# A change to a kernel

A Trainium2 kernel in raw Bass. Each change is traced through the code before it is run; then its result is given, and at the end why.

## The inputs

From the reference program:

~~~python
kernel_name = 'mk_gnn_resnorm_d4_gnn_r16_0c8bf1'
~~~

The reference program's inputs, by name, type and shape:

~~~text
x: float32 [6250, 256]
src: int32 [106250]
dst: int32 [106250]
edge_weight: float32 [106250]
L0_gnn_weight: float32 [256, 256]
L0_gnn_attn_l: float32 [4, 64]
L0_gnn_attn_r: float32 [4, 64]
L1_gnn_W: float32 [256, 256]
L2_gnn_W1: float32 [256, 256]
L2_gnn_b1: float32 [256]
L2_gnn_W2: float32 [256, 256]
L2_gnn_b2: float32 [256]
L3_gnn_W: float32 [256, 256]
~~~

## The kernel

This version passes the check below. Parts that the changes do not touch are left out, as marked.

~~~python
from contextlib import ExitStack
import concourse.bass as bass
from concourse import mybir
F32 = mybir.dt.float32
F32R = mybir.dt.float32r
BF16 = mybir.dt.bfloat16
I32 = mybir.dt.int32
U32 = mybir.dt.uint32
ALU = mybir.AluOpType
ACT = mybir.ActivationFunctionType
AX = mybir.AxisListType
N, D, E = 6250, 256, 106250
P = 128
NBK = 49
LAST = N - (NBK - 1) * P
EC = 831
ETAIL = E - (P - 1) * EC
NC = 18
# ... lines 19 to 22 left out
NPOS = NPR + 1
# ... lines 24 to 26 left out
NDW = max(ND.values())
NBW = NBK - NDW
# ... lines 29 to 31 left out
PW = {b: i for i, b in enumerate([*range(NBW, NBK), *D1])}
NC1 = 13
PERM, FIRST_PAIR, LAST_PAIR = 9, 6, 6
NM1, HOT_AHEAD = 7, 4
# ... lines 36 to 40 left out
NG, NM, NX = 7, 4, 4
# ... lines 42 to 46 left out
NDEG = (EC + 7) // 8
# ... lines 48 to 59 left out
NCOL, NOWN = 25, 4
TAIL4 = 8
NG4, NM4, NR4 = 7, 3, 3
SELF = NCOL + NOWN
# ... lines 64 to 69 stand in the diff
HEAD = (0, 1, 2, 5, 6, 3, 4)
HEAD_BLOCKS = [PB_ * i + j for i in HEAD for j in range(PB_)]
HEAD_PARTS = [range(0, 4), range(4, PB_)]
NHEAD = 2 * len(HEAD)
class Lane:
    def __init__(self, e):
        self.e, self.past = e, {}
    def wait_ge(self, sem, value):
        if value > self.past.get(sem, 0):
            self.past[sem] = value
            self.e.wait_ge(sem, value)
# ... lines 81 to 86 left out
def follow_first(groups, blocks_before):
    V_, S_, T_ = [], [], []
# ... lines 89 to 96 left out
    def open_(g):
        for i in range(3):
            k = put("soft", g, i)
        S_.append((k + 1, ("exp", g)))
# ... lines 101 to 121 left out
    for at_, b in ready:
# ... lines 123 to 131 left out
def follow_late():
    V_, S_, T_ = [], [], []
# ... lines 134 to 173 left out
    for at_, b in ready:
# ... lines 175 to 198 left out
def first_order():
    turns, products = [], []
# ... lines 201 to 216 left out
def chunks_of(p):
    return (len(GB1) if p == 1 else NB0[p]) * NC
def dense_of(p, k):
    return min(ND[p] * NBK, LEAD[p] + k * (ND[p] * NBK - LEAD[p]) // (chunks_of(p) - SLACK[p]))
def early_units(p, k):
    return min(AHEAD[3], TAIL * max(0, k + 1 - (chunks_of(2) - SLACK[2]))) if p == 2 else 0
def build_order():
    dense = {(2 * d + 1) * NBK // (2 * NDW): NBW + d for d in range(NDW)}
    others = iter(range(NBW))
    return [dense[i] if i in dense else next(others) for i in range(NBK)]
BORDER = build_order()
def pace():
    work = [17.9 if b >= NBW else 14.4 if b in D1 else 11.5 for b in BORDER]
    scale = (chunks_of(1) - FIRST_PAIR - LAST_PAIR) / sum(work)
    return [FIRST_PAIR + sum(work[:i]) * scale for i in range(NBK + 1)]
PACE = pace()
def columns():
    slots = [(2 * NBK + k) % NG for k in range(chunks_of(1))]
    starts = [k for k, s in enumerate(slots) if s in (0, 4) or k == 0]
    return [range(a, b) for a, b in zip(starts, starts[1:] + [chunks_of(1)])]
# ... lines 237 to 240 left out
def spread_units():
    first, last = ([PACE[BORDER.index(b) + n] for b in D1] for n in (0, 1))
    room = min(y - x for x, y in zip(last, first[1:])) - 24
    return [[int(x + 4 + u * room / NBK) for u in range(NBK)] for x in last]
UNITS1 = spread_units()
def complete(p):
    if p == 1:
        return sorted([(NC * (n + 1), b) for n, b in enumerate(GB1)] + [(ks[-1] + 1, b) for ks, b in zip(UNITS1, D1)])
    done = [(NC * (b + 1), b) for b in range(chunks_of(p) // NC)]
    for i in range(NBK - chunks_of(p) // NC):
        done.append((min(k for k in range(chunks_of(p) + 1) if dense_of(p, k) >= NBK * (i + 1)), NB0[p] + i))
    return sorted(done)
ORDER = {0: list(range(NBK)), **{p: [b for _, b in complete(p)] for p in (1, 2, 3)}}
PLACE = {p: {b: i for i, b in enumerate(order)} for p, order in ORDER.items()}
def follow_pass(p):
    V_, S_, T_ = [], [], []
# ... lines 257 to 263 stand in the diff
                k += 1
            S_.append((k, ("relu", b)))
            k += 1
        elif p == 1:
            for at_, name in ((0, "wsum"), (0, "wmask"), (0, "wdeg"), (0, "sum"), (1, "stat"), (2, "aggr"), (3, "vpe"), (5, "newton0"),
                              (6, "newton1"), (7, "newton2"), (8, "newton3"), (9, "nmr"), (9, "d2")):
                if name != "wsum" or b in D1:
                    V_.append((k + at_, (name, b)))
            S_ += [(k + 4, ("root", b)), (k + 10, ("normalize", b))]
            k += 11
        else:
# ... lines 275 to 277 left out
            S_.append((k, ("root", b)))
            k += 1
            for name in ("newton0", "newton1", "newton2", "newton3", "nmr"):
                V_.append((k, (name, b)))
# ... lines 282 to 289 stand in the diff
    return [step for d, step in steps if d == k or (k == end and d >= end)]
def pair_at(b, j):
    return j if j <= b // 2 else j - 1
def last_place(b, pair):
    return max(j for j in range(NPOS) if pair_at(b, j) == pair)
def positions_of(b):
    return [j for j in range(NPOS) if b >= NBW or b in D1 or pair_at(b, j) not in MERGED]
# ... lines 297 to 327 left out
def build_steps():
    V_, S_, T_ = [], [], []
    for i, b in enumerate(BORDER):
# ... lines 331 to 343 left out
        for x, j in enumerate(places):
            at_ = int(PACE[i] + x * (PACE[i + 1] - PACE[i]) / len(places))
# ... lines 346 to 372 left out
def head_steps():
    V_, S_, T_ = [], [], []
    end = chunks_of(3)
    k0 = min(k for k in range(end) if dense_of(3, k) >= ND[3] * NBK) + 2
    there = {b: d + 1 for d, (kind, b) in FOLLOW[3][1] if kind == "table"}
# ... lines 378 to 417 left out
def general(nc, ctx, a, out, XS, TAB, settled):
    sb = lambda n, s, d=F32: ctx.enter_context(nc.sbuf_tensor(n, s, d))
# ... lines 420 to 451 left out
    scale = {1: gd[0], 2: gd[1], 3: gd[1], 4: gd[2]}
    def vector(e):
        n = [0]
        def done(ins, name=None):
# ... lines 456 to 463 left out
        for s_, v in settled():
# ... lines 465 to 481 left out
        def sums(item, key, idx, weighted, take):
            for g, blocks in enumerate(groups):
                step(e.tensor_scalar, gkg[:, :], key[:, :], float(-g * GB * P), None, ALU.add, name=(item, g))
                base, p0 = n[0], pe0[item] + g * (EC + 1) + 1
                with e.Fori(0, EC) as i:
# ... lines 487 to 489 left out
                    e.tensor_copy(gic[:, :], idx[:, bass.ds(i, 1)]).then_inc(s_gv, 1)
                    e.wait_ge(s_gv, i * 4 + (base + 3))
                    if weighted:
                        e.tensor_scalar(gM[:, :], giota[:, :], gkc[:, 0:1], gR[:, 1:2], ALU.is_equal, ALU.mult).then_inc(s_gv, 1)
                    else:
                        e.tensor_scalar(gM[:, :], giota[:, :], gkc[:, 0:1], None, ALU.is_equal).then_inc(s_gv, 1)
# ... lines 496 to 523 left out
        def table(q):
# ... lines 525 to 564 left out
    def tensor(e):
        def turn(src):
# ... lines 567 to 626 left out
        for t_, n_ in ((gki[0], "dst"), (gki[1], "src"), (gw, "edge_weight")):
# ... lines 628 to 631 left out
        for t_, n_ in zip(gW, ("L1_gnn_W", "L2_gnn_W1", "L2_gnn_W2", "L3_gnn_W")):
            dma(t_[:, :, :], a[n_].rearrange("(t p) d -> p t d", p=P), s_gd)
        for t_, n_ in zip(gb, ("L2_gnn_b1", "L2_gnn_b2")):
# ... lines 635 to 646 left out
def program(nc, a, out):
# ... lines 648 to 653 left out
    with ExitStack() as ctx:
# ... lines 655 to 660 left out
        def tiles(stack):
            return lambda n, s, d=F32: stack.enter_context(nc.sbuf_tensor(n, s, d))
        whole = ExitStack()
        sb = tiles(whole)
# ... lines 665 to 669 left out
        d1, d2, d3 = (sb(f"d{i}", [P, NBK]) for i in range(3))
        rstd = rq[4]
        bank = [whole.enter_context(nc.psum_tensor(f"PS{i}", [P, 512], F32)) for i in range(8)]
        PA, PT, PH, PR, PC = bank[0:2], bank[2], bank[3], bank[4], bank[5]
# ... lines 674 to 681 stand in the diff
        cr = [sb(f"cr{i}", [P, PB_, 512], F32R) for i in range(2)]
        br = [sb(f"br{i}", [P, PB_, 512], BF16) for i in range(3)]
        last.close()
        passes = ExitStack()
        sb = tiles(passes)
        H = sb("H", [P, NBK, D])
        rows4 = ExitStack()
        sb = tiles(rows4)
        H4 = sb("H4", [P, NBK, D])
        aw = [sb(f"aw{i}", [P, 7, P]) for i in range(NAW)]
        rows4.close()
        early = ExitStack()
        sb = tiles(early)
        win = sb("win", [P, 3, HC * P], I32)
        fst, rowi = sb("fst", [P, 2], I32), sb("rowi", [P, 1], U32)
# ... lines 697 to 709 left out
        srcN, dstN = sb("srcN", [P, NBK], U32), sb("dstN", [P, NBK], U32)
        cnt = sb("cnt", [P, 2 * NBK])
        off98, pi = sb("off98", [P, 1]), [sb(f"pi{i}", [P, 1], I32) for i in range(3)]
        st98, sti = sb("st98", [P, 1]), sb("sti", [P, 1], U32)
        degI, dkI = sb("degI", [P, NBK]), sb("dkI", [P, NBK])
        keyi = sb("keyi", [P, EC], I32)
        early.close()
        late = ExitStack()
        sb = tiles(late)
# ... lines 719 to 722 left out
        late.close()
        sb = tiles(passes)
# ... lines 725 to 733 left out
        S = sb("S", [P, HC, P], BF16)
# ... lines 735 to 752 left out
        prefix = sb("prefix", [P, NC * NPOS], BF16)
        prefixT = sb("prefixT", [P, NC * NMP], BF16)
        celltop, owntop = sb("celltop", [P, NMP], BF16), sb("owntop", [P, 2 * NMP], BF16)
        counted = [sb(f"counted{i}", [P, len(TG) + 1], BF16) for i in range(2)]
# ... lines 757 to 779 stand in the diff
        R = [sb(f"R{i}", [P, 2 * D], F32R) for i in range(NR - 1)]
        turned2 = ExitStack()
# ... lines 782 to 787 stand in the diff
        degrees_ = ExitStack()
        sb = tiles(degrees_)
        hi, lof = sb("hi", [P, EC], BF16), sb("lof", [P, EC], BF16)
# ... lines 791 to 796 stand in the diff
        iot4 = sb("iot4", [P, P])
        fourth.close()
        sb = tiles(passes)
# ... lines 800 to 814 left out
        heads = lambda t_: t_.rearrange("p (h d) -> p h d", h=4)
# ... lines 816 to 819 left out
        s_io, s_tr, s_xt, s_pj, s_ev = sem("s_io"), sem("s_tr"), sem("s_xt"), sem("s_pj"), sem("s_ev")
        s_mm, s_nt, s_st, s_wn, s_tot = sem("s_mm"), sem("s_nt"), sem("s_st"), sem("s_wn"), sem("s_tot")
        s_rw, s_ng, s_tw = sem("s_rw"), sem("s_ng"), sem("s_tw")
        s_dg, s_ds, s_sqd, s_ex, s_sq, s_nm, s_hid = (sem(n_) for n_ in ("s_dg", "s_ds", "s_sqd", "s_ex", "s_sq", "s_nm", "s_hid"))
# ... lines 824 to 831 left out
        s_t2 = [sem(f"s_t2{i}") for i in range(2)]
        s_t3, s_h3 = [sem(f"s_t3{i}") for i in range(2)], [sem(f"s_h3{i}") for i in range(8)]
        s_dgs, s_sq3, s_bad, s_w4, s_wt = sem("s_dgs"), sem("s_sq3"), sem("s_bad"), sem("s_w4"), sem("s_wt")
# ... lines 835 to 841 left out
        L = {n: sem(f"l_{n}") for n in ("w0", "dst0", "dst1", "row", "atl", "atr", "sN", "sNt", "dN", "dNt", "src", "win",
                                        "W1", "W2", "W3", "W4", "b1", "b2")}
        l_x = [sem(f"l_x{i}") for i in range(9)]
# ... lines 845 to 850 stand in the diff
        def turn_at(p, i):
            return 2 * NBK + (p - 1) * NBK + i
        def turn_of(p, b):
            return TURN0["table", b] if p == 1 else turn_at(p, PLACE[p - 1][b])
        def project_at(p, i):
            return NBK + (p - 1) * NBK + i
        def project_of(p, b):
            return PRODUCT0["table", b] if p == 1 else project_at(p, PLACE[p - 1][b])
        def project_with(n):
# ... lines 860 to 862 left out
            return PRODUCT0["rows", i // 2] if kind == "edge" else PRODUCT0["table", i]
        def places(n):
            return NX0 if n < len(TURNS0) else NX if n < turn_at(3, 0) else NX // 2
        def xT_of(n):
            return (xT0 if n < len(TURNS0) else xT)[n % places(n)]
        def slot_free(w, n):
# ... lines 869 to 871 left out
            elif m < MOFF[2]:
                w.wait_ge(s_mm, m + 1)
            else:
                w.wait_ge(s_v, at["low", m])
        def weighed_before(i):
            return sum(b >= NBW for b in BORDER[:i])
        def counted_before(i):
            return sum(b in D1 for b in BORDER[:i])
        def fills():
            return [(kind, i, m_) for i, b in enumerate(BORDER) for m_ in range(NSG)
                    for kind in (("keep", "keepw") if b >= NBW else ("keep", "keepc") if b in D1 else ("keep",))
# ... lines 883 to 885 left out
        RING = [PB[0], PB[1], PH]
# ... lines 887 to 923 left out
        def rows_there(w, p, b):
            if p == 2:
                w.wait_ge(s_h3[b // 7 if b < NBK - 1 else 7], 16)
            else:
                w.wait_ge(s_ev, project_of(3, b) + 1)
# ... lines 929 to 953 left out
        def closings():
            out = []
            for g in KEPT:
                at_ = behind_group(g) if g else 0
# ... lines 958 to 966 left out
        def vector(e):
# ... lines 968 to 1077 left out
            def soft(g, i):
# ... lines 1079 to 1084 left out
                if i == 0:
                    w.wait_ge(s_ev, PRODUCT0["rows", s7.stop - 1] + 1)
# ... lines 1087 to 1271 left out
            def sums_there(b):
                if b in D1:
                    w.wait_ge(s_u1, NC1 * (D1.index(b) + 1))
                else:
                    w.wait_ge(s_mm, NC * (G1[b] + 1))
            def sums(p, b):
# ... lines 1278 to 1280 left out
                if b < NB0[p]:
                    w.wait_ge(s_mm, MOFF[p] + NC * (b + 1))
# ... lines 1283 to 1285 left out
            def follow(p, step):
# ... lines 1287 to 1307 left out
                elif kind == "own":
                    w.wait_ge(L["b1" if p == 2 else "b2"], 16)
                    rows_there(w, p, b)
                    if i < 3:
                        w.wait_ge(s_tr, turn_at(p + 1, 0))
                    elif p == 2:
                        w.wait_ge(s_tr, turn_at(3, i - 2))
                    else:
                        after(("sum", 3, ORDER[3][i - 3]))
                    done(e.scalar_tensor_tensor(out=hbi, in0=rows_in(p)[:, b, :], scalar=d2[:, sl], in1=(b1[:, :] if p == 2 else b2),
# ... lines 1318 to 1322 left out
                elif kind == "rest":
                    after(("sum", 2, b) if p == 2 else ("bias", b))
                    done(e.scalar_tensor_tensor(out=hbi, in0=PA[b % 2][:, D:2 * D], scalar=d2[:, sl], in1=hbi,
# ... lines 1326 to 1339 left out
                elif kind.startswith("newton"):
                    w.wait_ge(s_sq, NGRP + (0 if p == 1 else NBK) + i + 1)
                    newton(("rstd", p, b), int(kind[6:]), rstd[:, b, 0:wide2], q2[:, b, 0:wide2], [t_[:, b, 0:wide2] for t_ in rq])
# ... lines 1343 to 1345 left out
                                                op0=ALU.mult, op1=ALU.mult), ("nmr", p, b))
                else:
                    done(e.tensor_tensor(d2[:, sl], rstd[:, b, 1:2], dk[:, sl], ALU.mult), ("d2", b))
# ... lines 1349 to 1363 stand in the diff
            def degrees(i):
                c0, B = i * 8, big[i % 2]
                g = min(8, EC - c0)
                w.wait_ge(s_dgs, i - 1)
                for q in range(0, g, 2):
                    g2 = min(2, g - q)
                    done(e.tensor_tensor(column_pair(B, q)[:, :, 0:g2], irep2[:, :, 0:g2],
                                         lof[:, c0 + q:c0 + q + g2].unsqueeze(1).to_broadcast([P, P, g2]), ALU.is_equal))
                g2 = 2 - g % 2
                done(e.tensor_tensor(high_pairs(B, g, g2), irep2[:, 0:NBK, 0:g2].unsqueeze(1).to_broadcast([P, g // g2, NBK, g2]),
                                     hi[:, c0:c0 + g].rearrange("p (q g) -> p q g", g=g2).unsqueeze(2).to_broadcast([P, g // g2, NBK, g2]),
                                     ALU.is_equal), ("degS", i))
            twos = lambda t_: t_.rearrange("p c (t v) -> p c t v", v=2)
            def merge(i):
                part_ = lambda q: merging[:, 300 * q:300 * q + 300]
                full = lambda q: part_(q).rearrange("p (g b) -> p g b", b=NBK + 1)
                there, row, mine, t_, both = (full(q) for q in range(5))
# ... lines 1381 to 1390 left out
                if i == 0:
                    w.wait_ge(s_ce, NBK)
                    done(e.tensor_scalar(there, dst_, 0.5, None, ALU.is_ge))
# ... lines 1394 to 1426 left out
            def behind_(step):
# ... lines 1428 to 1432 left out
                if kind == "lanes":
                    w.wait_ge(s_dgs, NDEG)
# ... lines 1435 to 1556 left out
                elif kind == "deg":
# ... lines 1558 to 1560 left out
                    if b < NDEG:
                        degrees(b)
                elif kind == "dinv" and b == 0:
                    w.wait_ge(s_dgs, NDEG)
                    done(e.tensor_scalar(degS[:, :], PR[:, 0:NBK], 1.0, None, ALU.add), "degS")
                elif kind == "dinv" and b == 1:
                    w.wait_ge(s_sq3, 1)
                    for i in range(4):
                        newton("d3n", i, d3[:, :], degS[:, :], [t_[:, :] for t_ in rs])
# ... lines 1570 to 1580 left out
            def low(q):
                b = HEAD_BLOCKS[q]
                i = PLACE[3][b]
                w.wait_ge(s_hi, q + 1)
                w.wait_ge(s_t4[i % 4], 16 * (i // 4 + 1))
                e.tensor_tensor(HH[:, 0, b, :], H[:, b, :], HH[:, 1, b, :].bitcast(F32), ALU.subtract).then_inc(s_lo, 1)
            def aggregate(p):
# ... lines 1588 to 1594 stand in the diff
                    if k + ahead < end:
                        onehot(p, k + ahead)
                    for step in other[k]:
                        behind_(step)
                    for step in due(FOLLOW[p][0], k, end):
                        follow(p, step)
                for step in due(FOLLOW[p][0], end, end):
# ... lines 1602 to 1607 left out
            for k, step in HEAD_STEPS[0]:
                if k >= chunks_of(3):
# ... lines 1610 to 1618 left out
            def close(s):
                ps = bank4(s)
                if s in DENSE4:
                    g = s // 4
                    w.wait_ge(s_e4, NHEAD)
                    w.wait_ge(s_p4, PIECES.index((g, PB_ - 1)) + 1 if g else 0)
                else:
                    w.wait_ge(s_m4, max(u for u, x in enumerate(USES4) if MB0 + x[1] == s) + 1)
                done(e.scalar_tensor_tensor(out=X[:, s, :], in0=ps[:, 0:D], scalar=d3[:, s:s + 1], in1=X[:, s, :],
                                            op0=ALU.mult, op1=ALU.add))
                w.wait_ge(s_v, n[0])
                done(e.scalar_tensor_tensor(out=X[:, s, :], in0=ps[:, D:2 * D], scalar=d3[:, s:s + 1], in1=X[:, s, :],
                                            op0=ALU.mult, op1=ALU.add), ("sum", 4, s))
# ... lines 1632 to 1652 left out
            def low4(n_):
                both = R[n_ % NR4]
# ... lines 1655 to 1671 left out
        def scalar(e):
# ... lines 1673 to 1681 left out
            def turned(i):
# ... lines 1683 to 1685 left out
                e.copy(xT_of(i)[:, :, :].rearrange("p t n -> p (t n)"), turns(i)[:, 0:D]).then_inc(s_xt, 1)
            def rows(b):
                w.wait_ge(s_pj, PRODUCT0["rows", b] + 1)
                e.copy(H[:, b, :], PB[b % 2][:, 0:D])
                e.copy(alb[:, b, :], PB[b % 2][:, D:D + 4]).then_inc(s_ev, 1)
            def table(p, b):
                i = PLACE[p - 1][b]
                w.wait_ge(s_pj, project_of(p, b) + 1)
                if p == 1 and b < NRAW:
                    w.wait_ge(s_v, at["mix", b])
                    e.copy(H[:, b, :], projected(p, b)[:, 0:D]).then_inc(s_ev, 1)
# ... lines 1697 to 1700 left out
                elif p == 2:
                    w.wait_ge(s_v, at["d2", b])
                    if i >= 2:
                        w.wait_ge(s_t2[i % 2], 16 * (i // 2))
# ... lines 1705 to 1713 left out
                e.activation(rows_, projected(p, b)[:, 0:D], ACT.Copy, scale=d_[:, b:b + 1]).then_inc(s_ev, 1)
                if p == 4:
                    w.wait_ge(s_ev, project_at(p, i) + 1)
                    w.wait_ge(s_t4[i % 4], 16 * (i // 4))
                    dma(TAB[4][b * P:b * P + rows_of(b), :], H[0:rows_of(b), b, :], s_t4[i % 4])
            def normalize(p, b, name):
                w.wait_ge(s_v, at["nmr", p, name])
                e.activation(X[:, b, :], X[:, b, :], ACT.Identity, bias=nmr[:, b:b + 1], scale=rstd[:, b, 0:1]).then_inc(s_nm, 1)
            def first(step):
# ... lines 1723 to 1734 left out
                elif kind == "scale":
                    w.wait_ge(s_v, at["d1"])
                    w.wait_ge(s_ev, project_of(1, b) + 1)
                    e.activation(H[:, b, :], H[:, b, :], ACT.Copy, scale=d1[:, b:b + 1]).then_inc(s_sc, 1)
# ... lines 1739 to 1742 left out
            def follow(p, step):
                kind, b = step
                if kind == "relu":
                    w.wait_ge(s_v, at["rest", 2, b] if b < NB0[2] else at["sum", 2, b])
                    hbi = hb[PLACE[2][b] % 3][:, :]
# ... lines 1748 to 1754 left out
                elif kind == "turned":
                    turned(turn_of(p + 1, b))
                else:
                    table(p + 1, b)
            for b in range(NBK):
                turned(TURN0["edge", 2 * b])
                turned(TURN0["edge", 2 * b + 1])
                if b >= 1:
                    rows(b - 1)
                if b - 1 in AMONG:
                    table(1, AMONG[b - 1])
                if b in AMONG:
                    turned(turn_of(1, AMONG[b]))
# ... lines 1768 to 1774 left out
            def weight_columns(i):
                w.wait_ge(s_v, at["wn", 5])
                w.wait_ge(s_mm, COLUMNS[i][-1] - NG + 1)
                for ks in runs_of(COLUMNS[i]):
                    slot, _ = gather_of(pass_gather(1, ks[0]))
                    b, c = block_of(1, ks[0]), ks[0] % NC
                    ins = e.copy(Gs[:, slot:slot + len(ks), D], wD[:, b, c:c + len(ks)])
                ins.then_inc(s_wc, 1)
            def weighted_rows(p, k):
# ... lines 1784 to 1793 stand in the diff
                w.wait_ge(s_v, at["own", 3, b])
                w.wait_ge(s_ev, project_of(4, b) + 1)
                e.copy(HH[:, 1, b, :], H[:, b, :]).then_inc(s_hi, 1)
            def behind_(step):
# ... lines 1798 to 1815 left out
                elif step[0] == "cells":
# ... lines 1817 to 1819 left out
                    if i >= 2:
                        w.wait_ge(s_cc, NPOS * counted_before(i - 1))
                        n_ = BATCH0[i - 1] - 1
                        w.wait_ge(s_v, max(at["pairhot", n_], at.get(("weighted", n_), 0)))
                    own = BORDER[i] // 2
                    both = PC[:, 0:2 * NPOS].rearrange("p (q t) -> p q t", t=NPOS)
                    w.wait_ge(s_v, at["most0"])
                    for g0, g1, t0 in merged_columns(own):
                        e.copy(cellsG[:, :, g0:g1, BORDER[i]], both[:, :, t0:t0 + g1 - g0])
                    if own in MERGED:
                        e.copy(ownG[:, :, BORDER[i] - MB0, :], both[:, :, own:own + 2])
# ... lines 1831 to 1875 left out
            def aggregate(p):
                other = behind(p, 1)
                end = chunks_of(p)
                if p == 1:
# ... lines 1880 to 1892 stand in the diff
                    for step in due(FOLLOW[p][1], k, end):
                        follow(p, step)
                for step in due(FOLLOW[p][1], end, end):
# ... lines 1896 to 1900 left out
            e.copy(W4[:, 0, 0:D], PT[:, 0:D])
            e.copy(W4[:, 1, 0:D], PA[1][:, 0:D]).then_inc(s_w4, 1)
            for p in (1, 2, 3):
                aggregate(p)
            for k, step in HEAD_STEPS[1]:
                if k >= chunks_of(3):
# ... lines 1907 to 1922 left out
            def rows4_(n_):
                w.wait_ge(s_g4[n_ % NG4], 16 * (n_ // NG4 + 1))
                w.wait_ge(s_m4, LAST_USE4[n_ - NR4] + 1 if n_ >= NR4 else 0)
                if n_ < NR4:
                    w.wait_ge(s_mm, MOFF[4])
                e.copy(R[n_ % NR4][:, 0:D], G4[:, n_ % NG4, :]).then_inc(s_rw4, 1)
            def last_pass():
                steps = [(PIECE0[j - 1] + 0.8 + (PIECE0[j] - PIECE0[j - 1]) * 0.21 * part_, cast, j, part_) for j in range(1, len(PIECES), 2) for part_ in range(3)]
                steps += [(at_ + 1, finish, f) for f, (at_, _) in enumerate(FINISH4)]
                steps += [(at_, normal, s_) for at_, s_ in NORMAL4]
# ... lines 1933 to 1944 left out
                w = Lane(e)
                for _, do, *x in steps4[-TAIL4:]:
                    do(*x)
# ... lines 1948 to 1954 stand in the diff
                    w.wait_ge(s_ev, project_at(2, NBK))
                pt = turns(i)
                e.transpose(pt[:, 0:P], src[:, 0:P], ident[:, :])
                e.transpose(pt[:, P:2 * P], src[:, P:2 * P], ident[:, :]).then_inc(s_tr, 1)
            def first_rows(b):
                w.wait_ge(s_v, at["wa"])
                d_, s_ = (TURN0["edge", 2 * b + i] for i in range(2))
                w.wait_ge(s_xt, s_ + 1)
                if b >= 2:
                    w.wait_ge(s_ev, PRODUCT0["rows", b - 2] + 1)
                xd, xs, ps = xT_of(d_), xT_of(s_), PB[b % 2]
                e.matmul(ps[:, 0:D + 4], xd[:, 0, :], W0[:, 0, 0:D + 4], start=True, stop=False)
                e.matmul(ps[:, 0:D + 4], xd[:, 1, :], W0[:, 1, 0:D + 4], start=False, stop=False)
                e.matmul(ps[:, D:D + 4], xs[:, 0, :], W0[:, 0, D + 4:D + 8], start=False, stop=False)
                e.matmul(ps[:, D:D + 4], xs[:, 1, :], W0[:, 1, D + 4:D + 8], start=False, stop=True).then_inc(s_pj, 1)
            def multiply(p, b, Wt):
                w.wait_ge(s_xt, turn_of(p, b) + 1)
                if p == 1 and b >= 2:
                    w.wait_ge(s_ev, project_of(p, b - 2) + 1)
# ... lines 1974 to 1980 stand in the diff
                e.matmul(ps, xt[:, 0, :], Wt[:, 0, 0:D], start=True, stop=False)
                e.matmul(ps, xt[:, 1, :], Wt[:, 1, 0:D], start=False, stop=True).then_inc(s_pj, 1)
            def windows(q):
# ... lines 1984 to 1989 left out
                for i, c in enumerate(range(5) if q % 2 == 0 else range(5, HC)):
                    ins = e.transpose((PH, PR)[q % 2][:, i * 98:(i + 1) * 98], src_[:, c * P:(c + 1) * P], ident[0:98, 0:98])
# ... lines 1992 to 2003 left out
            e.transpose(PA[0][:, 0:NBK], dlo[0:NBK, 0:8, :].rearrange("p b c -> p (b c)")[:, 0:P], ident[0:NBK, 0:NBK])
            e.transpose(PA[0][:, 64:64 + NBK], wD[0:NBK, 0:8, :].rearrange("p b c -> p (b c)")[:, 0:P], ident[0:NBK, 0:NBK]).then_inc(s_nt, 1)
            w.wait_ge(s_v, at["cnt"])
            e.matmul(PA[0][0:98, 128:129], cnt[:, :], ones[:, 0:1], start=True, stop=True).then_inc(s_st, 1)
            WT = {1: W1, 2: W2, 3: W3, 4: W4}
            WS = {1: "W1", 2: "W2", 3: "W3"}
            def follow(p, step):
                kind, b = step
                if kind == "turn":
                    if p == 2:
                        w.wait_ge(s_hid, PLACE[2][b] + 1)
                    else:
                        w.wait_ge(*normalized(p, PLACE[p][b]))
# ... lines 2017 to 2023 left out
            for b in range(NBK):
                for i in range(2):
                    slot, arrived = gather_of(2 * b + i)
                    w.wait_ge(s_g[slot], arrived)
# ... lines 2028 to 2047 left out
            def behind_(step):
# ... lines 2049 to 2094 left out
                elif kind == "pair":
                    j = step[2]
                    pair, (n_, q) = pair_at(b, j), BATCH[i, j]
                    ps = half(fill_bank("keep", i, pair // 2), pair)
# ... lines 2099 to 2107 left out
                elif kind == "count":
                    j, d = step[2], D1.index(b)
                    pair, (n_, q) = pair_at(b, j), BATCH[i, j]
                    ps = half(fill_bank("keepc", i, pair // 2), pair)
                    w.wait_ge(s_v, at["pairhot", n_])
                    w.wait_ge(s_ce, i + 1)
                    if j == 0 and d:
                        w.wait_ge(s_ev, project_of(2, D1[d - 1]) + 1)
# ... lines 2116 to 2122 left out
                elif kind == "weigh":
                    j = step[2]
                    pair, (n_, q) = pair_at(b, j), BATCH[i, j]
                    ps = half(fill_bank("keepw", i, pair // 2), pair)
# ... lines 2127 to 2141 left out
            def degrees(n_):
# ... lines 2143 to 2150 left out
                ins.then_inc(s_dgs, 1)
# ... lines 2152 to 2158 left out
            def unit(p, u):
                d, s_ = u // NBK, u % NBK
                b = NB0[p] + d
                ps = PB[d % 2][:, 0:D]
# ... lines 2163 to 2189 left out
            def aggregate(p):
                other = behind(p, 2)
                end = chunks_of(p)
                for k in range(end):
                    b, c = k // NC, k % NC
                    m = MOFF[p] + k
                    ps = PA[b % 2][:, 0:D + 1 if p == 1 else 2 * D]
                    slot, arrived = gather_of(pass_gather(p, k))
# ... lines 2198 to 2203 left out
                    if c == 0 and b >= 2:
                        if p > 1:
                            w.wait_ge(s_v, at["rest", p, b - 2])
                        else:
                            w.wait_ge(s_ev, project_of(2, GB1[b - 2]) + 1)
                    if c == 0 and b < 2 and p == 2:
                        w.wait_ge(s_ev, project_at(2, NBK))
                    if c == 0 and b < 2 and p == 3:
                        last_ = chunks_of(2) // NC - 2
                        w.wait_ge(s_v, at["rest", 2, last_ + (b - last_) % 2])
                    if c == 0 and p == 1 and b < 2:
                        w.wait_ge(s_ev, project_of(1, NBK - 1) + 1)
                        w.wait_ge(s_w4, 1)
                    if p == 1:
                        w.wait_ge(s_wc, 1 + next(i for i, ks in enumerate(COLUMNS) if k in ks))
# ... lines 2219 to 2225 stand in the diff
                        follow(p, step)
                if p < 3:
                    for u in range(early_units(p, end - 1), AHEAD[p + 1]):
                        unit(p + 1, u)
                for step in due(FOLLOW[p][2], end, end):
                    if p == 3 and step == ("turn", ORDER[3][-1]):
# ... lines 2232 to 2240 left out
            w.wait_ge(s_xt, turn_at(2, 0))
            for i in range(2):
                for j in range(2):
                    ins = e.transpose((PT, PA[1])[i][:, j * P:(j + 1) * P], W4r[:, j, i * P:(i + 1) * P], ident[:, :])
# ... lines 2245 to 2249 left out
            def use4(u):
# ... lines 2251 to 2256 left out
                rows_ = HH[:, :, MB0 + s_, :] if c == SELF else R[n_ % NR4][:, :]
# ... lines 2258 to 2284 left out
        def gpsimd(e):
# ... lines 2286 to 2294 left out
            def rows(i):
                slot, _ = gather_of(i)
# ... lines 2297 to 2299 left out
                e.indirect_dma_start(G[slot][:, 0:D], None, a["x"],
                                     bass.IndirectOffsetOnAxis(ap=ids[:, i // 2:i // 2 + 1], axis=0)).then_inc(s_g[slot], 16)
# ... lines 2302 to 2328 left out
            def aggregate(p):
# ... lines 2330 to 2335 left out
                for k in range(chunks_of(p)):
                    slot, _ = gather_of(pass_gather(p, k))
                    slot_free(w, pass_gather(p, k))
                    e.indirect_dma_start(G[slot][:, 0:D], None, TAB[p][0:N, :],
                                         bass.IndirectOffsetOnAxis(ap=idx[:, block_of(p, k), k % NC:k % NC + 1], axis=0)).then_inc(s_g[slot], 16)
# ... lines 2341 to 2356 left out
        def sync(e):
# ... lines 2358 to 2370 left out
            def store(p, b):
                r, i = rows_of(b), PLACE[p - 1][b]
                w.wait_ge(s_ev, project_of(p, b) + 1)
# ... lines 2374 to 2380 left out
            def keep(kind, i, m_):
# ... lines 2382 to 2390 left out
                else:
                    n_ = weighed_before(i) * NSG + m_
                    dma(AW[b - NBW, :, m_ * 512:m_ * 512 + wid], awp[n_ % 3][:, 0:wid], s_wp[n_ % 3])
            def load(p, n_):
# ... lines 2395 to 2400 left out
                if i == NAW - 1:
                    w.wait_ge(s_mm, MOFF[2])
                dma(aw[i % NAW][:, :, :].rearrange("p s d -> p (s d)"),
                    AW[NB0[p] - NBW + n_ // 7, :, (n_ % 7) * 7 * P:(n_ % 7 + 1) * 7 * P], s_la[i % NAW])
# ... lines 2405 to 2409 left out
            def second_bias():
                w.wait_ge(s_t2[0], 16 * ((NBK + 1) // 2))
                w.wait_ge(s_t2[1], 16 * (NBK // 2))
                dma(b2, a["L2_gnn_b2"].rearrange("(o d) -> o d", o=1).to_broadcast([P, D]), L["b2"])
            def loads(p):
# ... lines 2415 to 2421 stand in the diff
                    g = GROUP_OF[b]
                    dma(XS[:, GROUPS[g] * D:GROUPS[g + 1] * D], X[:, group(g), :].rearrange("p b d -> p (b d)"), s_xs)
            blocks_in = lambda r: range(7 * r, min(7 * r + 7, NBK - 1)) if r < 7 else [NBK - 1]
            def rows_back(r, table):
                if r < 7:
                    n_ = len(blocks_in(r))
                    dma(H[:, 7 * r:7 * r + n_, :], table[7 * r * P:(7 * r + n_) * P, :].rearrange("(b p) d -> p b d", p=P), s_h3[r])
                else:
                    dma(H[0:LAST, NBK - 1, :], table[(NBK - 1) * P:N, :], s_h3[r])
            def reload2(r):
                i = max(PLACE[1][b] for b in blocks_in(r))
                w.wait_ge(s_u1, NC1 * len(D1))
                w.wait_ge(s_tb1, 16 * NBK)
                w.wait_ge(s_t2[0], 16 * (i // 2 + 1))
                w.wait_ge(s_t2[1], 16 * ((i + 1) // 2))
                rows_back(r, TAB[2])
            stored = {s_[2]: d for d, s_ in stores(1)}
            free = UNITS1[-1][-1] + 4
            reload_at = [max(free + r * (chunks_of(1) - free) // 6, *(stored[b] + 4 for b in blocks_in(r))) for r in range(6)]
            for _, (do, *args) in by_due(stores(1) + [(d + 1, (keep, *s_)) for d, s_ in BUILD[1] if s_[0] in ("keep", "keepw")]
                                         + [(BUILD[1][-1][0] + 2 if n_ < NAW - 1 else chunks_of(1), s_) for n_, (_, s_) in enumerate(loads(2)[:NAW])]
# ... lines 2443 to 2446 left out
            at_once = [(min(k for k in range(chunks_of(2) + 1) if k == chunks_of(2) or dense_of(2, k) >= 7 * (DN0[3] + n_ - NAW + 1)) + 1, (load, 3, n_)) for n_ in range(7)]
            for _, (do, *args) in by_due(loads(2)[NAW:] + [(6, (sources,)), (10, (second_bias,))] + stores(2) + [(min(d, chunks_of(2) - 1), s_) for d, s_ in at_once]):
# ... lines 2449 to 2457 left out
            for n in range(NHEAD - 4):
                if n in (6, 7):
                    w.wait_ge(s_mm, MOFF[4])
# ... lines 2461 to 2522 left out
~~~

## The check

Each version is built for the chip and then run in the instruction-level simulator with its race detector on. The run must end, and the outputs must be finite and agree with the reference within bounds. A version can fail by a data race, a semaphore race, a deadlock, NaN or inf, wrong values, a read of memory that it has not written, or a refusal by the build. The simulator fills memory that was never written with NaN and refuses most reads of bytes that still belong to an earlier tile.

## Change 1, to the kernel above

~~~diff
--- before.py
+++ after.py
@@ -64,6 +64,9 @@
 CAST_PARTS = [(0, 3), (3, 5), (5, 7)]
 KEYS_AT = 11
 NAW, NR = 4, 3
+RINGS, HOTS = {2: 5, 3: 7}, {2: 8, 3: 10}
+ROWS_BEFORE, HOTS_BEFORE, SUMS_LATER = {2: 3, 3: 4}, {1: HOT_AHEAD, 2: 2, 3: 3}, {2: 3, 3: 4}
+CLOSE_BY = 24
 FILL_C = 1
 TW = 4
 TG = [range(c, min(c + TW, NC)) for c in range(0, NC, TW)]
@@ -257,7 +260,9 @@
     for k, b in complete(p):
         rest = ("rest",) if p > 1 and b < NB0[p] else ("none",)
         if p > 1:
+            room = max(0, (chunks_of(p) - CLOSE_BY - k) // 2)
             V_.append((max(k - 2, 0), ("own", b)))
+            k += min(SUMS_LATER[p], room)
         if p == 2:
             for name in ("sum", *rest):
                 V_.append((k, (name, b)))
@@ -282,8 +287,14 @@
                 k += 1
             S_.append((k, ("normalize", b)))
             k += 1
-        T_ += [(k, ("turn", b)), (k + 2, ("multiply", b))]
-        S_ += [(k + 1, ("turned", b)), (k + 3, ("table", b))]
+        if p == 1:
+            at_ = (0, 1, 2, 3)
+        else:
+            there, back = ROWS_BEFORE[p], SUMS_LATER[p]
+            later = [there, there + back, 2 * there + back, 2 * (there + back)]
+            at_ = [i + min(x, max(0, room - SUMS_LATER[p])) for i, x in enumerate(later)]
+        T_ += [(k + at_[0], ("turn", b)), (k + at_[2], ("multiply", b))]
+        S_ += [(k + at_[1], ("turned", b)), (k + at_[3], ("table", b))]
     return by_due(V_), by_due(S_), by_due(T_)
 FOLLOW = [None] + [follow_pass(p) for p in (1, 2, 3)]
 def due(steps, k, end):
@@ -674,8 +685,8 @@
         PB = [bank[6], bank[7]]
         half = lambda t_, i: t_[:, (i % 2) * D:(i % 2 + 1) * D]
         bank1 = lambda b: PT if b in D1 else PA[G1[b] % 2]
-        turns = lambda i: (PT, PA[1])[i % 2] if i < 3 * NBK else bank1(ORDER[1][i - 3 * NBK]) if i < 4 * NBK else PT
-        projected = lambda p, b: (PH, PA[0])[b % 2] if p == 1 else bank1(b) if p == 2 else PH
+        turns = lambda i: (PT, PA[1])[i % 2] if i < 3 * NBK else bank1(ORDER[1][i - 3 * NBK]) if i < 4 * NBK else half(PT, i)
+        projected = lambda p, b: (PH, PA[0])[b % 2] if p == 1 else bank1(b) if p == 2 else half(PH, PLACE[p - 1][b])
         last = ExitStack()
         sb = tiles(last)
         HH = sb("HH", [P, 2, NBK, D], F32R)
@@ -757,23 +768,40 @@
         fill2 = sb("fill2", [P, FILL_C])
         M_more = [sb(f"M{i}", [P, P]) for i in range(NM, NM1)]
         behind_pieces = sb("behind_pieces", [P, 136])
-        W2 = sb("Wt1", [P, 2, D])
+        second = ExitStack()
+        W2 = tiles(second)("Wt1", [P, 2, D])
+        second.close()
+        R3 = sb("R3", [P, 2 * D], F32R)
         Gs = sb("Gs", [P, NG, D + 1])
         G = [Gs[:, i, :] for i in range(NG)]
         onehots = ExitStack()
         M = [tiles(onehots)(f"M{i}", [P, P]) for i in range(NM)] + M_more
         onehots.close()
         Mr = [sb(f"Mr{i}", [P, P], F32R) for i in range(NM)]
-        idx = sb("idx", [P, NBK, NC], U32)
-        dlo, wD = sb("dlo", [P, NBK, NC]), sb("wD", [P, NBK, NC])
+        def hots_behind(name, dtype):
+            edges = ExitStack()
+            t_ = tiles(edges)(name, [P, NBK, NC], dtype)
+            edges.close()
+            sb(f"{name}_kept", [P, NBW, NC], dtype)
+            Mr.extend([sb(f"Mr{len(Mr) + i}", [P, P], F32R) for i in range(3)])
+            sb(f"{name}_rest", [P, 16])
+            return t_
+        idx = hots_behind("idx", U32)
+        dlo = sb("dlo", [P, NBK, NC])
+        wD = hots_behind("wD", F32)
         iot, ident, ones = sb("iot", [P, P]), sb("ident", [P, P]), sb("ones", [P, P])
         pid = sb("pid", [P, 1])
         base128 = sb("base128", [P, NBK])
         W0 = sb("W0", [P, 2, 264])
         W3 = sb("Wt2", [P, 2, D])
-        tst = sb("tst", [P, 2, D])
+        staged = ExitStack()
+        tst = tiles(staged)("tst", [P, 2, D])
+        staged.close()
+        R4 = sb("R4", [P, 2 * D], F32R)
         W4, W4r = W0, tst
-        b1, b2 = sb("bc0", [P, D]), tst[:, 0, :]
+        b1 = sb("bc0", [P, D])
+        unused = lambda t_: t_[:, NBW:NBK, :].rearrange("p b c -> p (b c)")
+        b2 = unused(dlo)[:, 0:D]
         hb = [sb(f"hb{i}", [P, D]) for i in range(3)]
         atl, atr, wtmp = hb
         xT = [sb(f"xT{i}", [P, 2, P]) for i in range(NX // 2)]
@@ -782,6 +810,7 @@
         xT += [tiles(turned2)(f"xT{i}", [P, 2, P]) for i in range(NX // 2, NX)]
         turned2.close()
         R.append(sb(f"R{NR - 1}", [P, 2 * D], F32R))
+        R += [R3, R4]
         fourth = ExitStack()
         sb = tiles(fourth)
         key4, idx4 = sb("key4", [P, NMP, 2, SELF + 1]), sb("idx4", [P, NMP, 2, NCOL + NOWN], U32)
@@ -791,6 +820,9 @@
         irep2 = sb("irep2", [P, P, 2], BF16)
         big = [sb(f"big{i}", [P, 8 * (P + NBK)], BF16) for i in range(2)]
         degrees_.close()
+        third = ExitStack()
+        R += [tiles(third)(f"R{i}", [P, 2 * D], F32R) for i in range(len(R), RINGS[3])]
+        third.close()
         sb = tiles(fourth)
         G4 = sb("G4", [P, NG4, D])
         Mr4 = [sb(f"Mr4{i}", [P, P], F32R) for i in range(NM4)]
@@ -845,6 +877,15 @@
         def gather_of(n):
             return n % NG, 16 * (n // NG + 1)
         MOFF = {1: 0, 2: chunks_of(1), 3: chunks_of(1) + chunks_of(2), 4: chunks_of(1) + chunks_of(2) + chunks_of(3)}
+        def ring(sizes):
+            used_by, out = {}, {}
+            for p in (2, 3):
+                for k in range(chunks_of(p)):
+                    m, i = MOFF[p] + k, k % sizes[p]
+                    out[m] = i, used_by.get(i, MOFF[2] - 1) + 1
+                    used_by[i] = m
+            return out
+        ROWS_AT, HOTS_AT = ring(RINGS), ring(HOTS)
         block_of = lambda p, k: GB1[k // NC] if p == 1 else k // NC
         def pass_gather(p, k):
             return 2 * NBK + MOFF[p] + k
@@ -1349,15 +1390,17 @@
             def onehot(p, k):
                 m = MOFF[p] + k
                 b, c = block_of(p, k), k % NC
-                w.wait_ge(s_mm, m - (NM1 if p == 1 else NM) + 1)
                 if p == 1:
+                    w.wait_ge(s_mm, m - NM1 + 1)
                     ins = e.tensor_scalar(M[m % NM1][:, :], iot[:, :], dlo[:, b, c:c + 1], None, ALU.is_equal)
                 else:
-                    ins = e.tensor_scalar(Mr[m % NM][:, :], iot[:, :], dlo[:, b, c:c + 1], None, ALU.is_equal)
+                    hot, read = HOTS_AT[m]
+                    w.wait_ge(s_mm, read)
+                    ins = e.tensor_scalar(Mr[hot][:, :], iot[:, :], dlo[:, b, c:c + 1], None, ALU.is_equal)
                 done(ins, ("M", m))
                 if p > 1:
                     slot, _ = gather_of(pass_gather(p, k))
-                    both = R[m % NR]
+                    both = R[ROWS_AT[m][0]]
                     w.wait_ge(s_rw, m - MOFF[2] + 1)
                     done(e.scalar_tensor_tensor(out=both[:, D:2 * D], in0=G[slot][:, 0:D], scalar=wD[:, b, c:c + 1],
                                                 in1=both[:, 0:D].bitcast(F32), op0=ALU.mult, op1=ALU.subtract), ("low", m))
@@ -1588,7 +1631,7 @@
                 other = behind(p, 0)
                 if p == 1:
                     w.wait_ge(s_wn, 6)
-                end, ahead = chunks_of(p), HOT_AHEAD if p == 1 else 1
+                end, ahead = chunks_of(p), HOTS_BEFORE[p]
                 for k in range(ahead):
                     onehot(p, k)
                 for k in range(end):
@@ -1784,10 +1827,15 @@
                 m = MOFF[p] + k
                 slot, arrived = gather_of(pass_gather(p, k))
                 w.wait_ge(s_g[slot], arrived)
-                w.wait_ge(s_mm, m - NR + 1)
-                if m < MOFF[2] + NR:
+                at_, read = ROWS_AT[m]
+                w.wait_ge(s_mm, read)
+                if m == MOFF[2]:
                     w.wait_ge(s_pj, project_at(2, NBK))
-                e.activation(R[m % NR][:, 0:D], G[slot][:, 0:D], ACT.Copy, scale=wD[:, k // NC, k % NC:k % NC + 1]).then_inc(s_rw, 1)
+                    w.wait_ge(s_t2[0], 16 * ((NBK + 1) // 2))
+                    w.wait_ge(s_t2[1], 16 * (NBK // 2))
+                if m == MOFF[3]:
+                    w.wait_ge(s_dgs, NDEG)
+                e.activation(R[at_][:, 0:D], G[slot][:, 0:D], ACT.Copy, scale=wD[:, k // NC, k % NC:k % NC + 1]).then_inc(s_rw, 1)
             def high(q):
                 b = HEAD_BLOCKS[q]
                 w.wait_ge(s_dn, DN0[4])
@@ -1880,13 +1928,13 @@
                     for i in range(2):
                         weight_columns(i)
                 else:
-                    for k in range(2):
+                    for k in range(ROWS_BEFORE[p]):
                         weighted_rows(p, k)
                 for k in range(end):
                     if p == 1 and k in COLUMNS_AT:
                         weight_columns(COLUMNS_AT[k])
-                    if p > 1 and k + 2 < end:
-                        weighted_rows(p, k + 2)
+                    if p > 1 and k + ROWS_BEFORE[p] < end:
+                        weighted_rows(p, k + ROWS_BEFORE[p])
                     for step in other[k]:
                         if step[0] != "deg":
                             behind_(step)
@@ -1948,7 +1996,7 @@
         def tensor(e):
             w = Lane(e)
             def turn(i, src):
-                w.wait_ge(s_xt, i - 1 if i < turn_at(2, 0) else i)
+                w.wait_ge(s_xt, i - 1 if i < turn_at(2, 0) or i > turn_at(3, 0) else i)
                 if i >= turn_at(2, 0):
                     w.wait_ge(s_w4, 1)
                 if i == turn_at(3, 0):
@@ -1974,7 +2022,7 @@
                 elif p == 1:
                     w.wait_ge(s_v, at["wn", 5])
                 elif p > 1:
-                    w.wait_ge(s_ev, project_of(p, b))
+                    w.wait_ge(s_ev, project_of(p, b) - (p > 2 and PLACE[p - 1][b] > 0))
                 if p == 3 and PLACE[2][b] == 0:
                     built(w)
                 xt, ps = xT_of(turn_of(p, b)), projected(p, b)[:, 0:D]
@@ -2219,7 +2267,7 @@
                         w.wait_ge(s_g[slot], arrived)
                         e.matmul(ps, M[m % NM1][:, :], G[slot][:, 0:D + 1], start=c == 0, stop=c == NC - 1).then_inc(s_mm, 1)
                     else:
-                        e.matmul(ps, Mr[m % NM][:, :], R[m % NR][:, :], start=c == 0, stop=c == NC - 1).then_inc(s_mm, 1)
+                        e.matmul(ps, Mr[HOTS_AT[m][0]][:, :], R[ROWS_AT[m][0]][:, :], start=c == 0, stop=c == NC - 1).then_inc(s_mm, 1)
                     for step in other[k]:
                         behind_(step)
                     for step in due(FOLLOW[p][2], k, end):
@@ -2415,7 +2463,7 @@
                 free = lambda u: min(k for k in range(chunks_of(p) + 1) if dense_of(p, k) >= u)
                 return [(free(max(0, 7 * (n_ - NAW + 1))), (load, p, n_)) for n_ in range(ND[p] * 7)]
             def stores(p):
-                return [(d + 1, (store, p + 1, s_[1])) for d, s_ in FOLLOW[p][1] if s_[0] == "table"]
+                return [(d + 1 + (ROWS_BEFORE[p] if p > 1 else 0), (store, p + 1, s_[1])) for d, s_ in FOLLOW[p][1] if s_[0] == "table"]
             for b in range(NBK):
                 store(1, b)
                 if b + 1 in GROUPS:
~~~

### Trace

1. The hunks, in order.
 - Constants RINGS, HOTS, ROWS_BEFORE, HOTS_BEFORE, SUMS_LATER and CLOSE_BY.
 - `follow_pass` delays sum, rest, turn, turned, multiply and table for p 2 and 3.
 - `turns` and `projected` use halves of PT and PH for the last two passes.
 - R3 lies over Wt1, R4 over tst, Mr4..6 over the idx tail, Mr7..9 over the wD tail, and b2 moves into the dlo tail.
 - R5 and R6 lie over the degree tiles.
 - `ring` yields ROWS_AT and HOTS_AT.
 - `onehot`, `weighted_rows` and the PE matmul index by these, with new waits on s_mm, s_t2 and s_dgs.
 - The lookahead changes: one-hots 2 and 3, rows 3 and 4.
 - The PE waits on s_xt and s_ev loosen by one. `stores` moves later.

2. Ring sizes. R starts with NR-1 = 2 tiles, gets R2 by `R.append`, then R3 and R4: 5 for pass 2. `third` adds range(5, 7): 7 for pass 3. Mr has 4, then 3 and 3: 10. The list in `extend` is built before the append, so the names are Mr4..6 and Mr7..9. Indices k % 5, 7, 8 and 10 are all in range, and names do not repeat.

3. Ring reuse. Pass 2, k=0: slot 0, read = MOFF[2]. k=5: slot 0, read = MOFF[2]+1, so the matmul of k=0 is complete. In pass 3 `used_by` keeps the last reader of each slot across the change of size. Slots never used give MOFF[2]. Vector's write to the low half waits `s_rw >= m-MOFF[2]+1`, after Scalar's wait. PE's matmul consumes after low m, and low m follows M m on the Vector count. Ordered.

4. R3 over Wt1. W2's last reader is the last product of table 2. Scalar waits `s_pj >= project_at(2, NBK)` at m == MOFF[2], before any R write of the pass; later m follow on the same strict FIFO queue. R4 over tst: W4r is read by the W4 transposes, and Scalar copies their result before `aggregate(1)`. b2 has left tst. Nothing else printed reads tst in passes 2 and 3.

5. Mr4..9 over idx and wD. Do gathers or weights still read the tail? Pass 1 gathers precede their matmuls, and the first writes wait s_mm >= MOFF[2]. `weight_columns` likewise feeds those matmuls. Passes 2 and 3 read blocks b < NB0[p]; the tail starts at NBW = NBK - max(ND). This is safe if ND[2] and ND[3] are equal; their values are left out. Size: kept + 384 + 16 words must cover 882, so NBW >= 27 suffices; that constant is also left out.

6. b2 over the dlo tail: 256 words. `second_bias` waits for all TAB[2] stores on s_t2. Each follows a table, hence a sum, hence the matmuls and their one-hots, so pass 1 reads of dlo are over. Vector waits `L["b2"]` before `own` of pass 3.

7. R5 and R6 over hi, lof, irep2 and big. `w.wait_ge(s_dgs, NDEG)` at m == MOFF[3] means PE finished every degree product, and these depend on Vector's comparisons. Would Scalar wait for ever? Only if degree steps lay inside pass 3. Their pass is in left-out lines; table 4 early in pass 3 needs d3, which needs s_dgs NDEG, so they come early. G4 shares the bytes later, but its gathers read TAB[4] with all rows, and the last table 4 needs the last sum, hence every pass 3 matmul. Closed by data.

8. Progress. Scalar iteration u issues row u+3 in pass 2, which needs matmul u-2. A turn falls at relu + there, a turned at +there+back+1, a multiply at +2*there+back+2, a table at +2*(there+back)+3: offsets 3, 7, 11, 15. Each consumer's iteration is not before its producer's. Vector's one-hot k+2 needs row k+2, issued at Scalar iteration k-1. In pass 3, one-hot k+3 needs row k+3, also issued at k-1, and row u+4 needs matmul u-3. No cycle.

9. hb reuse. `own` i waits s_tr for turn i-3. A turn sits about 9 after its completion B, and needs one-hots issued by Vector iteration B+7. own i sits at B_i - 2, so B_i must exceed B_(i-3) by about 9. Sparse blocks finish every 18 chunks and dense ones are spread, so three completions span about 18 or more. It clears.

10. Order of steps. The delay is min(3, room) plus min(x, room-3). Room falls one per two chunks, and the two parts do not shrink together, so due times do not reorder blocks. At the end room is 0 and the offsets are the old 0, 1, 2, 3. s_xt, s_pj and s_ev stay in PLACE order. PA reuse at block b waits for rest b-2, now 3 or 4 chunks later against 18 available.

11. Halves of PT. Turn i waits s_xt >= i-1, so turned i-2 is done and its own half is free. turned i-1 may still read the other half. In pass 2, with completions over about 7 apart, PE's earlier matmul needed a row queued behind that turned, which orders them. When a dense and a sparse block finish close together, this does not hold: PE may write one half of PT while Scalar reads the other. The bytes are disjoint, but the Trainium skill states that two engines on one bank and quadrant collide even at disjoint columns.

12. Halves of PH. multiply i waits `project_of - 1`, so table i-2 is done and its half is free; table i-1 may read the other half. This is the same bank-level exposure. A start in one half clears bits of a finished group only, which harms no sum. The first product, PLACE 0, keeps the full wait, as does turn_at(3, 0).

13. xT has two places from turn_at(3, 0). turned i must follow multiply i-2; the wait line of `turned` is left out.

14. `stores` come later on sync. Each waits s_ev for its own table. Loads behind a store are delayed only until that table, which does not need a later load.

15. Weighing. Byte-level reuse is closed everywhere printed. The riskiest access is the half-bank overlap of PT and PH: it is not certain on every schedule and touches disjoint bytes, and the half's own reuse is closed by s_xt >= i-1 and s_ev >= project-1. Next is the idx tail, closed by s_mm >= MOFF[2] if the dense counts agree. The forecast is a pass, with a bank conflict as the chief alternative.

Verdict before the run: it passes the check (chance of passing: 62 in 100).

### Result

The version failed with a data race.

~~~text
PsumBankConflict: PSUM bank conflict (core 0): PE WRITE(PS2) and the earlier Activation READ(PS2) both use PSUM bank 2, partitions 0-31, and nothing orders them: the earlier instruction is Activation instruction #2864 and engine PE is only synchronized with Activation instructions through #2861.
Prior Instruction I-26912 : ACT TensorCopy wait:S[s_tr]>=201 out=[dt.float32@xT0_set:[[256, 128], [1, 256]]] in=[dt.float32@PS2_set:[[512, 128], [1, 256]]]  update:S[s_xt]++1
Current Instruction I-44933 :  PE Matmult wait:S[s_hid]>=6 out=[dt.float32@PS2_set+256:[[512, 128], [1, 128]]] in=[dt.float32@ident_set:[[128, 128], [1, 128]], dt.float32@hb2_set:[[256, 128], [1, 128]]] start_tensor_calc=True stop_tensor_calc=True is_transpose=True tile_size=(128, 128) tile_position=(0, 0) 
~~~

## Trying a fix

Step 11 found it, step 12 its twin on PH. `s_hid>=6` is turn 201, writing PS2+256 behind only `s_xt >= 200`; turned 200, reader after `s_tr>=201`, still reads PS2's other half. Repair needs both full waits, with due times spaced so Activation can reach each awaited copy.

~~~diff
--- before.py
+++ after.py
@@ -258,4 +258,5 @@
 def follow_pass(p):
     V_, S_, T_ = [], [], []
+    turned_by = made_by = 0
     for k, b in complete(p):
         rest = ("rest",) if p > 1 and b < NB0[p] else ("none",)
@@ -294,4 +295,7 @@
             later = [there, there + back, 2 * there + back, 2 * (there + back)]
             at_ = [i + min(x, max(0, room - SUMS_LATER[p])) for i, x in enumerate(later)]
+            held = max(0, turned_by - k - at_[0], made_by - k - at_[2])
+            at_ = [x + held for x in at_]
+            turned_by, made_by = k + at_[1], k + at_[3]
         T_ += [(k + at_[0], ("turn", b)), (k + at_[2], ("multiply", b))]
         S_ += [(k + at_[1], ("turned", b)), (k + at_[3], ("table", b))]
@@ -1997,5 +2001,5 @@
             w = Lane(e)
             def turn(i, src):
-                w.wait_ge(s_xt, i - 1 if i < turn_at(2, 0) or i > turn_at(3, 0) else i)
+                w.wait_ge(s_xt, i - 1 if i < turn_at(2, 0) else i)
                 if i >= turn_at(2, 0):
                     w.wait_ge(s_w4, 1)
@@ -2023,5 +2027,5 @@
                     w.wait_ge(s_v, at["wn", 5])
                 elif p > 1:
-                    w.wait_ge(s_ev, project_of(p, b) - (p > 2 and PLACE[p - 1][b] > 0))
+                    w.wait_ge(s_ev, project_of(p, b))
                 if p == 3 and PLACE[2][b] == 0:
                     built(w)
~~~

`s_xt >= i` and `s_ev >= project_of(p, b)` order every PE write to PT and PH after the previous Activation read. Without spacing, close completions could deadlock: the awaited copy lies behind rows needing later matmuls. `held` removes that and delays a block by at most about 4 or 5 chunks, small beside 18. Left are shifted stores and head steps in left-out lines, and a second fault in the tile overlays. Chance of passing: 70 in 100.

The patched version passed the check.

The run confirms the restored waits together with `held`; neither was run alone, and nothing was run on a chip. The patch cures the bank conflict and gives up the overlap of PE with Scalar inside `PT` and `PH`, so the `half` forms there gain nothing now. "every PE write to PT and PH" is too wide: the full waits stand only from `turn_at(2, 0)` and for `p > 1`, and earlier turns and products rest on other waits. The bound of "about 4 or 5 chunks" is not shown either: `turned_by` and `made_by` keep the delayed times, so delays can add up over close completions, and the spacing of completions rests on constants that are left out. Also, "needs both full waits" is too strong: separate banks, if free, would also order-proof them.

## Why change 1 failed

The deciding rule is per bank and 32-partition quadrant, not per byte; the message applies it, and the Trainium skill's PSUM page gives it for the hardware. Before the change, the full waits on `s_xt` and `s_ev` put each write after the previous copy. On a chip, accesses that do overlap raise error 1004, and the colliding reader mostly gets wrong data, even at disjoint columns.

The trace in hindsight. Step 11 reached the exact lines and the rule: "PE may write one half of PT while Scalar reads the other", with collision "even at disjoint columns". Step 15 then dropped it because it "is not certain on every schedule and touches disjoint bytes". The second ground is true of the bytes but no defence under the rule that step 11 had just stated. The first assumes that a race needs an actual overlap, when the check reports two accesses that nothing orders.

Step 11's ordering for completions "over about 7 apart", through the queued row, is sound for pass 2, and the step says that closer completions lack it. The trace never settled whether closer ones occur. The offsets of step 8 for pass 2 show the sharpest case: a turn is due at offset 3 and its turned at 7, so a completion fewer than 4 chunks later makes the next turn due first. From there up to about 7 chunks the turn is due no earlier than the copy, but the queued row still does not order the two. Step 8 is also one chunk off against relu: `k` grows by one after it, so the turn falls at relu + there + 1, and the offsets count from that later `k`. The race does not depend on this slip. `complete` sorts sparse and dense completions together with no minimum spacing.

Step 15's "the half's own reuse is closed" answered a byte question, not the bank question. Step 12's `PH` exposure is the same fault in kind, though no run shows it; the patched version closes both with the full waits.

To carry over. When a change splits one PSUM bank into halves and loosens a wait by one, require an order between the two engines over the whole bank and quadrant; disjoint columns and usual spacing do not supply it.
